# A change to a kernel

A Trainium2 kernel in raw Bass. Each change is traced through the code before it is run; then its result is given, and at the end why.

## The inputs

From the reference program:

~~~python
kernel_name = 'mk_gnn_resnorm_d4_gnn_r32_2d9e6f'
~~~

The reference program's inputs, by name, type and shape:

~~~text
x: float32 [50000, 48]
src: int32 [50000]
dst: int32 [50000]
edge_attr_40: float32 [50000, 40]
edge_weight: float32 [50000]
edge_weight1: float32 [50000, 1]
node_type_119: int32 [50000]
node_vec: float32 [50000]
L1_gnn_W1: float32 [48, 40]
L1_gnn_b1: float32 [48]
L1_gnn_W2: float32 [48, 48]
L1_gnn_b2: float32 [48]
L1_gnn_emb: float32 [119, 32]
L1_gnn_adaptW: float32 [32, 32]
L1_gnn_gamma: float32 [48]
L1_gnn_beta: float32 [48]
L2_gnn_W: float32 [48, 48]
L2_gnn_b: float32 [48]
L3_gnn_W: float32 [48, 48]
L3_gnn_b: float32 [48]
L3_gnn_gamma: float32 [48]
L3_gnn_beta: float32 [48]
~~~

## The kernel

This version passes the check below. Parts that the changes do not touch are left out, as marked.

~~~python
import concourse.bass as bass
from concourse import mybir
from contextlib import ExitStack
F32 = mybir.dt.float32
I32 = mybir.dt.int32
BF16 = mybir.dt.bfloat16
FP16 = mybir.dt.float16
ALU = mybir.AluOpType
ACT = mybir.ActivationFunctionType
AX = mybir.AxisListType
P = 128
N = 50000
H = 48
GE = 32
R = 40
NEL = 119
T = 392
FULL = N // P
REST = N - FULL * P
U = 8
IT = T // U
Q = 4
W = 4
SEGS = [(0, 17, 2), (17, 34, 3), (34, IT, 4)]
TA = T + W
C0 = H + 1
C1 = H + 2
K0 = H + GE
K1 = H + GE + 1
TABLES = 4
CH = 14
NC = T // CH
BIG = 2.0 ** 120
KEY = 2.0 ** 100
PARTS = 3
EPS = 1e-5
AW = 6568
PI = 3.141592653589793
class Tally:
    def __init__(self, sem):
        self.sem, self.base, self.per, self.it, self.k = sem, 0, 0, 0, 0
    def value(self):
        return self.base + self.k + (self.it * self.per if self.per else 0)
    def add(self, ins, n=1):
        ins.then_inc(self.sem, n)
        self.k += n
        return self.value()
    def turn(self, it, per):
        if not self.per:
            self.base += self.k
        self.it, self.per, self.k = it, per, 0
    def close(self, turns):
        self.base += turns * self.per
        self.per, self.it, self.k = 0, 0, 0
class Own:
    def __init__(self, eng, sem):
        self.eng, self.sem, self.k = eng, sem, 0
    def value(self):
        return self.k
    def add(self, ins):
        ins.then_inc(self.sem, 1)
        self.k += 1
        return self.k
    def renew(self):
        if self.k:
            self.eng.wait_ge(self.sem, self.k)
            self.eng.sem_clear(self.sem)
            self.k = 0
def is_reg(v):
    return not isinstance(v, int)
def wait(eng, sem, v):
    if is_reg(v) or v > 0:
        eng.wait_ge(sem, v)
def turns(eng, n, body):
    body(0)
    with eng.Fori(1, n - 1) as i:
        body(i)
    body(n - 1)
def together(*chains):
    live = list(chains)
    while live:
        live = [c for c in live if next(c, live) is not live]
def segments(eng, body):
    for n, (a, b, w) in enumerate(SEGS):
        body(a, w, w)
        with eng.Fori(a + 1, b - 1) as i:
            body(i, w, w)
        body(b - 1, w, SEGS[n + 1][2] if n + 1 < len(SEGS) else None)
def build(nc, x, src, dst, attr, ew, ew1, ntype, nvec, W1, b1, W2, b2, emb, adaptW, gamma, beta,
          L2W, L2b, L3W, L3b, L3g, L3be, out):
    ctx = ExitStack()
    with ctx:
        def sb(name, shape, dt=F32):
            return ctx.enter_context(nc.sbuf_tensor(name, shape, dt))
        def sem(name):
            return ctx.enter_context(nc.semaphore(name))
        def dram(name, shape, dt=F32):
            return nc.dram_tensor(name, shape, dt, kind="Internal").ap()
# ... lines 99 to 101 left out
        tab3 = dram("tab3", (P * T, PARTS * H), BF16)
        aggs = [dram(f"agg{k}", (P * T + P, C1)) for k in range(TABLES)]
        rows_d = [dram(f"rows{a}", (T * P,)) for a in range(3)]
        srcemb = dram("srcemb", (P, T * GE))
# ... lines 106 to 110 left out
        X = sb("X", [P, T, H])
        ACC = sb("ACC", [P, TA * C0])
# ... lines 113 to 138 left out
        EU = wsm[0:NEL, 192:256]
# ... lines 140 to 150 left out
        RI = ACC[:, 0:1024].bitcast(I32).rearrange("p (a b e) -> p a b e", a=2, b=4)
        RF = ACC[:, 1024:3584].rearrange("p (a b e) -> p a b e", a=5, b=4)
# ... lines 153 to 157 left out
        def cut(n):
            nonlocal o
            o += n
            assert o <= AW, o
            return A1[:, o - n:o]
# ... lines 163 to 168 left out
        NS = 5
# ... lines 170 to 186 left out
        junk1 = prod[0][:, 0:P]
        zero = cut(U * C1)
        att = [ACC[:, 160 * s:160 * s + 160].rearrange("p (k c) -> p k c", k=Q) for s in range(2)]
        vse = [ACC[:, 320 + 128 * s:448 + 128 * s].rearrange("p (k c) -> p k c", k=Q) for s in range(2)]
        attT = [ACC[0:R, 600 + 512 * s:1112 + 512 * s] for s in range(2)]
        hid = [ACC[0:H + 1, 1700 + 512 * s:2212 + 512 * s] for s in range(2)]
        msg = [ACC[:, 2800 + 200 * s:3000 + 200 * s].rearrange("p (k c) -> p k c", k=Q) for s in range(2)]
        osum = [ACC[:, 3200 + 200 * s:3400 + 200 * s].rearrange("p (k c) -> p k c", k=Q) for s in range(2)]
        eqm = [ACC[:, 3600 + 512 * s:4112 + 512 * s].rearrange("p (k c) -> p k c", k=Q) for s in range(2)]
        uv = ACC[:, 4700:4828].rearrange("p (k c) -> p k c", k=Q)
        m1 = ACC[:, 4900:5092].rearrange("p (k c) -> p k c", k=Q)
# ... lines 198 to 203 left out
        NCOL = CH * H
# ... lines 205 to 209 left out
        sqrs = [sbuf_, ubuf]
        sums = [small, [A1[:, 5100 + 16 * a:5100 + 16 * a + CH] for a in range(8)]]
        mean0 = [A1[:, NCOL * a:NCOL * (a + 1)] for a in (4, 5)]
        exps0 = [A1[:, NCOL * a:NCOL * (a + 1)] for a in (6, 7)]
# ... lines 214 to 219 left out
        psum = ctx.enter_context(nc.psum_tensor("psum", [P, 8, 512], F32))
        CR = 52
        states = dram("states", (P * T + P, CR))
        statev = states[0:P * T, :].rearrange("(p j) c -> p (j c)", p=P)
        RA = A1[:, U * K1:U * K1 + 2800]
# ... lines 225 to 231 left out
        r_go, r_zero, r_init, r_ld, r_use, r_pl, r_x, r_ix, r_st, r_q, r_bk, r_lm, r_ex, r_w, r_mm, r_df, r_dx, \
            r_new, r_sc, r_dv, r_mf, r_mx = (sem("r_" + n) for n in (
                "go", "zero", "init", "ld", "use", "pl", "x", "ix", "st", "q", "bk", "lm", "ex", "w", "mm", "df",
                "dx", "new", "sc", "dv", "mf", "mx"))
        s_const = sem("s_const")
# ... lines 237 to 263 left out
        s_al = [sem(f"s_al{g}") for g in range(2)]
        s_at, s_ac, s_hd, s_si, s_gt, s_ms, s_eq, s_os, s_oc, s_sx, s_rs = (sem(n) for n in (
            "s_at", "s_ac", "s_hd", "s_si", "s_gt", "s_ms", "s_eq", "s_os", "s_oc", "s_sx", "s_rs"))
        s_sc = [sem(f"s_sc{k}") for k in range(U)]
        s_ld = [sem(f"s_ld{g}") for g in range(2)]
# ... lines 269 to 288 left out
        def in2(j):
            return is_reg(j) or 0 <= j < IT
        def pipeline(eng, body):
            for i in range(-2, 3):
                body(i)
            with eng.Fori(0, (IT - 5) // 2) as q:
                body(q * 2 + 3)
                body(q * 2 + 4)
            for i in range(IT - 2, IT + 2):
                body(i)
        block = ctx.enter_context(nc.Block())
        @block.sync
        def _(sp):
# ... lines 302 to 340 left out
            def load_z(m, s):
                n = min(U * P, N - U * P * (IT - 1)) if (not is_reg(m) and m == IT - 1) else U * P
                wait(sp, s_zo, m - 1)
                sp.dma_start(zb[s][:, 0:n], ntype[bass.ds(m * (U * P), n)].partition_broadcast(NEL)).then_inc(s_zl[s], 16)
            def store_z(m, s):
                sp.wait_ge(s_ze, m * 1 + 1)
                sp.wait_ge(s_zx, m * 1 + 1)
                sp.dma_start(tab0v[:, bass.ds(m * U, U), :], st0[s]).then_inc(s_zs[s], 16)
                sp.dma_start(tab1v[:, bass.ds(m * U, U), H:K1], stu[s]).then_inc(s_zs[s], 16)
# ... lines 350 to 361 left out
            def rows0(it):
                for g in range(2):
                    n = it * 2 + g
                    wait(sp, s_rdone, n - 1)
                    wait(sp, s_key, n * Q - Q)
                    for to, a in ((drow[g], 0), (lrow[g], 2)):
                        sp.dma_start(to, rows_d[a][bass.ds(n * (Q * P), Q * P)].partition_broadcast(P)).then_inc(s_rl[g], 16)
            def side0(it):
                for g in range(2):
                    for k in range(Q):
                        sp.wait_ge(s_ga[g * Q + k], it * 16 + 16)
                    sp.dma_start(srcemb[:, bass.ds(it * (U * GE) + g * Q * GE, Q * GE)].rearrange("p (k c) -> p k c", k=Q),
                                 gat[:, g * Q:(g + 1) * Q, H:K0]).then_inc(s_vs[g], 16)
                for k in range(TABLES):
                    sp.dma_start(aggv[k][:, bass.ds(it * (U * C1), U * C1)], zero[:, :]).then_inc(s_zero, 16)
            sp.wait_ge(s_rowd, 96)
            sp.wait_ge(s_acz, 1)
            for k in range(TABLES):
                sp.dma_start(aggs[k][P * T:P * T + P, :], zero[:, 0:C1]).then_inc(s_zero, 16)
            rows0(0)
            with sp.Fori(0, IT - 1) as it:
# ... lines 383 to 386 left out
            def out0(c):
                sp.wait_ge(s_n0, c * 1 + 1)
                sp.dma_start(tab1v[:, bass.ds(c * CH, CH), 0:H], X[:, bass.ds(c * CH, CH), :]).then_inc(s_t1, 16)
# ... lines 390 to 407 left out
            with sp.Fori(1, IT - 1) as it:
                load1(it)
            load1(IT - 1, True)
            for k in range(U):
                sp.wait_ge(s_sc[k], 16 * IT)
            def load_a(c, s):
                wait(sp, s_agg, c - 1)
                for k in range(TABLES):
                    sp.dma_start(aload[s][k], aggv[k][:, bass.ds(c * (CH * C1), CH * C1)]).then_inc(s_ld[s], 16)
            def store_a(c, s):
                sp.wait_ge(s_n1, c * 1 + 1)
                sp.dma_start(tab2v[:, bass.ds(c * CH, CH), :], stg[s].rearrange("p j b c -> p j (b c)")).then_inc(s_t2[s], 16)
# ... lines 420 to 429 left out
            def out2(it):
                sp.wait_ge(s_n2, it * 1 + 1)
                sp.dma_start(tab3v[:, bass.ds(it * U, U), :], stg[0][:, 0:U].rearrange("p j b c -> p j (b c)")).then_inc(s_t3, 16)
            turns(sp, IT, out2)
            residual(2)
            def out3(c):
                sp.wait_ge(s_n3, c * 1 + 1)
                sp.dma_start(out[bass.ds(c * (CH * P), CH * P), :].rearrange("(j p) c -> p j c", p=P),
                             X[:, bass.ds(c * CH, CH), :]).then_inc(s_out, 16)
# ... lines 439 to 447 left out
        def _(pool):
            own = Tally(s_pl)
            def link(ins):
                pool.wait_ge(s_pl, own.add(ins))
            def tick(v):
                if is_reg(v):
                    pool.sem_inc(s_tick)
# ... lines 455 to 458 left out
            link(pool.affine_select(out=tril[:, :], in_=tril[:, :], compare_op=ALU.is_gt, fill=0.0,
                                    base=0, pattern=[[-1, P]], channel_multiplier=1))
            link(pool.iota(iota[:, :], [[1, W * P]], base=0, channel_multiplier=0, allow_small_or_imprecise_dtypes=True))
            link(pool.iota(pcol[:, 6:7], [[1, 1]], base=0, channel_multiplier=1, allow_small_or_imprecise_dtypes=True))
            link(pool.iota(trash, [[1, 1]], base=P * T, channel_multiplier=1, allow_small_or_imprecise_dtypes=True))
            pool.memset(ones[:, :], 1.0).then_inc(s_const, 1)
            def gathers(table, to, index, it, g, free):
                free()
                pool.tensor_copy(idx[:, g, :], index[:, bass.ds(it * U + g * Q, Q)]).then_inc(s_pl, 1)
                own.k += 1
                pool.wait_ge(s_pl, own.value())
                tick(it)
                for k in range(Q):
                    pool.indirect_dma_start(to(g * Q + k), None, table[:, :],
                                            bass.IndirectOffsetOnAxis(ap=idx[:, g, k:k + 1], axis=0)).then_inc(s_ga[g * Q + k], 16)
# ... lines 474 to 488 left out
                        pool.indirect_dma_start(to, None, table[:, :],
                                                bass.IndirectOffsetOnAxis(ap=idx[:, 0, 0:1], axis=0)).then_inc(r_x, 16)
                        pool.wait_ge(r_ix, n + 1)
                        tick(i)
                        pool.indirect_dma_start(rst, None, states[:, :],
                                                bass.IndirectOffsetOnAxis(ap=idx[:, 1, 0:1], axis=0)).then_inc(r_st, 16)
                        pool.wait_ge(r_new, n + 1)
                        tick(i)
                        pool.indirect_dma_start(states[:, :], bass.IndirectOffsetOnAxis(ap=idxs[:, 0, 0:1], axis=0),
                                                rnew, None).then_inc(r_sc, 16)
                    turns(pool, T, body)
            pool.wait_ge(s_prep, 1)
            pool.wait_ge(s_zs[0], 32 * (IT // 2 + 1))
            pool.wait_ge(s_zs[1], 32 * (IT // 2))
            def free0(it, g):
                n = it * 2 + g
                if is_reg(it) or it > 0:
                    pool.wait_ge(s_vs[g], it * 16)
                    pool.wait_ge(s_sc0, n * 4 - 4)
                    for k in range(Q):
                        pool.wait_ge(s_ga[g * Q + k], it * 16)
                    tick(it)
            def body0(it):
                own.turn(it, 2)
                for g in range(2):
                    gathers(tab0, lambda k: gat[:, k, 0:K0], gsrc, it, g, lambda: free0(it, g))
            turns(pool, IT, body0)
            own.close(IT)
            residual(0, tab0)
            pool.wait_ge(s_t1, 16 * NC)
            pool.wait_ge(s_zero, 16 * TABLES * (IT + 1))
            def free1(it, g):
                n = it * 2 + g
                if is_reg(it) or it > 0:
                    pool.wait_ge(s_ms, n * 1 - 1)
                    for k in range(Q):
                        pool.wait_ge(s_ga[g * Q + k], it * 16 + 16 * IT)
                    tick(it)
            def scatter(it, g):
                n = it * 2 + g
                pool.wait_ge(s_oc, n * 1 + 1)
                pool.wait_ge(s_sx, n * 1 + 1)
                for k in range(Q):
                    wait(pool, s_sc[(1 - g) * Q + k], it * 16 + 16 * g)
                tick(it)
                for k in range(Q):
                    pool.indirect_dma_start(aggs[k][:, :], bass.IndirectOffsetOnAxis(ap=idxs[:, g, k:k + 1], axis=0),
                                            osum[g][:, k, :], None, compute_op=ALU.add).then_inc(s_sc[g * Q + k], 16)
            def body1(it, last=False):
                own.turn(it, 2)
                own.k = 1
                gathers(tab1, lambda k: gat[:, k, :], gdst, it, 1, lambda: free1(it, 1))
                scatter(it, 0)
                if not last:
                    own.turn(it + 1, 2)
                    gathers(tab1, lambda k: gat[:, k, :], gdst, it + 1, 0, lambda: free1(it + 1, 0))
                scatter(it, 1)
            own.turn(0, 2)
            gathers(tab1, lambda k: gat[:, k, :], gdst, 0, 0, lambda: None)
            body1(0)
            with pool.Fori(1, IT - 1) as it:
                body1(it)
            body1(IT - 1, True)
            own.close(IT)
            for layer in range(2):
                if layer == 0:
                    pool.wait_ge(s_t2[0], 16 * (NC // 2))
                    pool.wait_ge(s_t2[1], 16 * (NC // 2))
                else:
                    pool.wait_ge(s_t3, 16 * IT)
                def free2(it, g):
                    n = it * 2 + g
                    if is_reg(it) or it > 0:
                        pool.wait_ge(s_mm2[layer], n * 1 - 1)
                        for k in range(Q):
                            pool.wait_ge(s_ga[g * Q + k], it * 16 + 16 * IT * (2 + layer))
                        tick(it)
                def body2(it):
                    own.turn(it, 2)
                    for g in range(2):
                        gathers((tab2, tab3)[layer], lambda k: gatb[:, k].rearrange("p b c -> p (b c)"), gsrc, it, g, lambda: free2(it, g))
                turns(pool, IT, body2)
                own.close(IT)
                residual(1 + layer, (tab2, tab3)[layer])
        @block.scalar
        def _(act):
            def tick(v):
                if is_reg(v):
                    act.sem_inc(s_tick)
            def emb_out(m, s):
                act.wait_ge(s_zm, m * 1 + 1)
                if is_reg(m) or m > 1:
                    act.wait_ge(s_zs[s], 16 * (m - s))
                ps = psum[:, s, :].rearrange("p (t c) -> p t c", c=2 * GE)
                act.copy(st0[s][:, :, H:K0], ps[:, :, 0:GE])
                act.copy(stu[s][:, :, 0:GE], ps[:, :, GE:2 * GE]).then_inc(s_ze, 1)
            emb_out(0, 0)
            emb_out(1, 1)
# ... lines 587 to 598 left out
                    def body(i):
                        act.wait_ge(r_lm, i + 1)
                        act.activation(rw[:, H:H + 1], rc[6], ACT.Exp).then_inc(r_ex, 1)
                        act.wait_ge(r_df, i + 1)
                        act.activation(rd2, rd2, ACT.Exp).then_inc(r_dx, 1)
                    turns(act, T, body)
                    def merge(c):
                        act.wait_ge(r_mf, c + 1)
                        act.activation(rdf, rdf, ACT.Exp).then_inc(r_mx, 1)
                    turns(act, NC, merge)
            def keys0(it, g):
                n = it * 2 + g
                act.wait_ge(s_rl[g], it * 32 + 32)
                wait(act, s_rdone, n - 1)
                tick(it)
                for k in range(Q):
                    act.activation(keyd[g][:, k, :], drow[g][:, k * P:(k + 1) * P], ACT.Abs,
                                   bias=dcol[:, bass.ds(it * U + g * Q + k, 1)], scale=KEY).then_inc(s_key, 1)
            def factors0(it, g, W):
                act.wait_ge(s_df, it * 2 + g + 1)
                d = dif[:, g, :, 0:Q * W]
                n = (it * 2 + g) * 3
                act.activation(d[:, 1], d[:, 0], ACT.Relu).then_inc(s_dx, 1)
                act.wait_ge(s_dx, n + 1)
                act.activation(d[:, 0], d[:, 0], ACT.Relu, scale=-1.0).then_inc(s_dx, 1)
                act.wait_ge(s_dx, n + 2)
                act.activation(d, d, ACT.Exp, scale=-1.0).then_inc(s_dx, 1)
            def group0(it, g, W, after):
# ... lines 627 to 636 left out
                wait(act, s_mm, n - 1)
                act.copy(wpar[:, g * Q:(g + 1) * Q, 0, :], wrow[:, g * Q:(g + 1) * Q, :]).then_inc(s_hi, 1)
                if g:
                    factors0(it, 0, W)
# ... lines 641 to 645 left out
            def body0(it, w, after):
                before[0] = next((SEGS[n - 1][2] for n, (a, _, _) in enumerate(SEGS) if n and not is_reg(it) and a == it), None)
                group0(it, 0, w, after)
                group0(it, 1, w, after)
# ... lines 650 to 652 left out
            factors0(IT - 1, 1, SEGS[-1][2])
            residual(0)
            def norm(y, sq, sm, c, n=CH):
                act.wait_ge(s_cen, c + 1)
                act.activation(sq[:, 0:n * H], y[:, 0:n * H], ACT.Square).then_inc(s_sq, 1)
                act.wait_ge(s_var, c + 1)
                act.activation(sm[2][:, 0:n], sm[1][:, 0:n], ACT.Sqrt, bias=epsc, scale=1.0 / H).then_inc(s_std, 1)
            def nodes0(q, exps=True, norms=True):
                for s in range(2 if exps else 0):
                    c = q * 2 + s
                    act.wait_ge(s_y0, c + 1)
                    act.activation(exps0[s], mean0[s], ACT.Relu, scale=-1.0).then_inc(s_e0, 1)
                    act.wait_ge(s_e0, c * 2 + 1)
                    act.activation(exps0[s], exps0[s], ACT.Exp, scale=-1.0).then_inc(s_e0, 1)
                if norms:
                    norms2(q * 2 - 2, q * 2 - 1, sums0)
            def norms2(a, b, sums=sums):
                act.wait_ge(s_cen, a + 1)
                act.activation(sqrs[0], rows_[0], ACT.Square).then_inc(s_sq, 1)
                act.wait_ge(s_cen, b + 1)
                act.activation(sqrs[1], rows_[1], ACT.Square).then_inc(s_sq, 1)
                for sm, c in zip(sums, (a, b)):
                    act.wait_ge(s_var, c + 1)
                    act.activation(sm[2], sm[1], ACT.Sqrt, bias=epsc, scale=1.0 / H).then_inc(s_std, 1)
            nodes0(0, norms=False)
            with act.Fori(1, NC // 2) as q:
                nodes0(q)
            nodes0(NC // 2, exps=False)
            asked = Tally(s_ask)
            asked.base = 1
            def answer(o_, i_, f, **kw):
                asked.k += 1
                act.wait_ge(s_ask, asked.value())
                act.activation(o_, i_, f, **kw).then_inc(s_ans, 1)
            def group1(it, g):
                n = it * 2 + g
                act.wait_ge(s_at, n * 1 + 1)
                act.copy(attT[g], psum[0:R, g, :]).then_inc(s_ac, 1)
                act.wait_ge(s_hd, n * 1 + 1)
                act.activation(hid[g][0:H, :], psum[0:H, 2 + g, :], ACT.Silu, bias=b1c).then_inc(s_si, 1)
                act.wait_ge(s_os, n * 1 + 1)
                if is_reg(it) or it > 0:
                    for k in range(Q):
                        act.wait_ge(s_sc[g * Q + k], it * 16)
                act.copy(osum[g], psum[:, 6 + g, 0:Q * C1].rearrange("p (k c) -> p k c", k=Q)).then_inc(s_oc, 1)
            def body1(it):
                group1(it, 0)
                group1(it, 1)
            act.wait_ge(s_acz, 2)
            turns(act, IT, body1)
            def nodes1(q):
                c = q * 2
                for s in range(2):
                    act.wait_ge(s_deg, c + s + 1)
                    act.activation(sums[s][5], sums[s][4], ACT.Sqrt).then_inc(s_dst, 1)
                norms2(c * 2 + NC, c * 2 + NC + 1)
                norms2(c * 2 + NC + 2, c * 2 + NC + 3)
                for s in range(2):
                    act.wait_ge(s_pa, c + s + 1)
                    if is_reg(q) or q > 0:
                        act.wait_ge(s_t2[s], q * 16)
                    act.copy(stg[s][:, :, 0, :], v3(rows_[s])).then_inc(s_pb, 1)
                for s in range(2):
                    act.wait_ge(s_pc, c + s + 1)
                    act.copy(stg[s][:, :, 1, :], v3(rows_[s])).then_inc(s_pd, 1)
            def v3(b, n=CH):
                return b[:, 0:n * H].rearrange("p (j c) -> p j c", c=H)
            turns(act, NC // 2, nodes1)
            residual(1)
            answer(cj, tbuf[:, 0:T], ACT.Sqrt)
            answer(smax[:, 0:T], tbuf[:, 0:T], ACT.Sqrt)
            asked.base, asked.k = asked.base + asked.k, 0
            def nodes2(i):
                js = bass.ds((i - 2) * U, U)
                if in2(i - 2):
                    act.wait_ge(s_pa, i + NC - 1)
                    wait(act, s_t3, (i - 2) * 16)
                    tick(i)
                    act.copy(stg[0][:, 0:U, 0, :], acc[:, js, :]).then_inc(s_pb, 1)
                if in2(i + 1):
                    act.wait_ge(s_ntp, i + 2)
                    wait(act, s_nmm, i + 1)
                    act.copy(hT[0:2 * H, :], psum[0:2 * H, 0, :]).then_inc(s_ncp, 1)
                if in2(i - 2):
                    act.wait_ge(s_pc, i + NC - 1)
                    act.copy(stg[0][:, 0:U, 1, :], v3(pbuf, U)).then_inc(s_pd, 1)
                if in2(i - 1):
                    act.wait_ge(s_ntp2, i)
                    wait(act, s_nmm2, i - 1)
                    act.copy(hT2, psum[0:2 * H, 2, :]).then_inc(s_ncp2, 1)
                if in2(i):
                    norm(n2buf, sbuf_, sums[0], i + 3 * NC, U)
                    act.wait_ge(s_na2, i + 1)
                    tick(i)
                    act.copy(X[:, bass.ds(i * U, U), :], v3(x2buf, U)).then_inc(s_nx, 1)
            pipeline(act, nodes2)
            def squares3(q):
                for s in range(2):
                    c = q * 2 + s
                    act.wait_ge(s_bs, c + 1 + NC)
                    if is_reg(q) or q > 0:
                        act.wait_ge(s_bm, c - 1 + NC)
                    tick(c)
                    act.activation(v3(sqrs[s]), acc[:, bass.ds(c * CH, CH), :], ACT.Square).then_inc(s_bq, 1)
            turns(act, NC // 2, squares3)
            answer(ybuf[:, 0:H], tbuf[:, 0:H], ACT.Sqrt, bias=epsc, scale=1.0 / N)
            def nodes3(q):
                norms2(q * 2 + 3 * NC + IT, q * 2 + 3 * NC + IT + 1)
            turns(act, NC // 2, nodes3)
        @block.tensor
        def _(pe):
            tile = [slice(k * P, (k + 1) * P) for k in range(U)]
            def tick(v):
                if is_reg(v):
                    pe.sem_inc(s_tick)
            def residual(r):
                pe.wait_ge(s_flag, 3)
                more = pe.value_load(flag[0:1, 0:1], min_val=0, max_val=T * P)
                with pe.If(more > 0):
                    def body(i):
                        n = i + T * r
                        pe.wait_ge(r_q, n + 1)
                        tick(i)
                        mm = pe.matmul(psum[:, 0, 0:P], ones[:, :], rdk, start=True, stop=True)
                        if r == 0:
                            mm = pe.matmul(psum[:, 0, P:2 * P], ones[:, :], rdl, start=True, stop=True)
                        mm.then_inc(r_bk, 1)
                        pe.wait_ge(r_w, n + 1)
                        tick(i)
                        pe.matmul(psum[:, 1, 0:CR - 2], req, rw[:, 0:CR - 2], start=True, stop=True).then_inc(r_mm, 1)
                    turns(pe, T, body)
            pe.wait_ge(s_const, 1)
# ... lines 785 to 791 left out
            pe.wait_ge(s_cp, 1)
            pe.matmul(psum[0:NEL, 0, 0:GE], embT, adT, start=True, stop=True).then_inc(s_tp, 1)
            pe.wait_ge(s_rowf, 1)
            for a in range(5):
# ... lines 796 to 800 left out
            pe.wait_ge(s_flag, 1)
            pe.matmul(psum[:, 6, 0:T], ones[0:1, :], tmpc[0:1, :], start=True, stop=True).then_inc(s_bb, 1)
            pe.wait_ge(s_flag, 2)
            pe.transpose(psum[0:1, 7, 0:P], flagr[:, :], ident[:, :]).then_inc(s_bb, 1)
            def emb_mm(m, s):
                pe.wait_ge(s_zo, m * 1 + 1)
                wait(pe, s_ze, m - 1)
                for k in range(U):
                    mm = pe.matmul(psum[:, s, k * 2 * GE:(k + 1) * 2 * GE], zoh[s][:, tile[k]], EU, start=True, stop=True)
                mm.then_inc(s_zm, 1)
            emb_mm(0, 0)
            emb_mm(1, 1)
            with pe.Fori(1, IT // 2) as q:
                emb_mm(q * 2, 0)
                emb_mm(q * 2 + 1, 1)
            emb_mm(IT - 1, 0)
            def group0(it, g, W):
                n = it * 2 + g
                wait(pe, s_cmb, n - 1)
                pe.wait_ge(s_oh, n * Q + Q)
                pe.wait_ge(s_edge, n * 1 + 1)
                for k in range(Q):
                    for w in range(W):
                        at = (k * W + w) * NS
                        pe.matmul(psum[:, 4 + g, at:at + NS], oneh[:, g * Q + k, tile[w]], wst[:, g * Q + k, 0:NS],
                                  start=True, stop=True)
                pe.wait_ge(s_par, n * 1 + 1)
                for k in range(Q):
                    for w in range(W):
                        at = ((k % 2) * W + w) * C0
                        for b in range(PARTS):
                            mm = pe.matmul(psum[:, 2 * g + k // 2, at:at + C0], oneh[:, g * Q + k, tile[w]],
                                           wpar[:, g * Q + k, b, :], start=b == 0, stop=b == PARTS - 1)
                mm.then_inc(s_mm, 1)
            def body0(it, w, _):
                group0(it, 0, w)
                group0(it, 1, w)
            segments(pe, body0)
            residual(0)
            def group1(it, g):
                n = it * 2 + g
                pe.wait_ge(s_al[g], it * 48 + 48 if is_reg(it) or it < IT - 1 or g == 0 else it * 48 + 64)
                wait(pe, s_ac, n - 1)
                tick(it)
                for k in range(Q):
                    t = pe.transpose(psum[0:R, g, tile[k]], att[g][:, k, :], ident[:, :])
                t.then_inc(s_at, 1)
                pe.wait_ge(s_ac, n * 1 + 1)
                wait(pe, s_si, n - 1)
                tick(it)
                pe.matmul(psum[0:H, 2 + g, :], W1T, attT[g], start=True, stop=True).then_inc(s_hd, 1)
                pe.wait_ge(s_si, n * 1 + 1)
                wait(pe, s_ms, n - 1)
                for k in range(Q):
                    mm = pe.matmul(psum[:, 4 + g, k * H:(k + 1) * H], hid[g][:, tile[k]], W2T, start=True, stop=True)
                mm.then_inc(s_gt, 1)
                pe.wait_ge(s_ms, n * 1 + 1)
                pe.wait_ge(s_eq, n * 1 + 1)
                wait(pe, s_oc, n - 1)
                for k in range(Q):
                    mm = pe.matmul(psum[:, 6 + g, k * C1:(k + 1) * C1], eqm[g][:, k, :], msg[g][:, k, :], start=True, stop=True)
                mm.then_inc(s_os, 1)
            def body1(it):
                group1(it, 0)
                group1(it, 1)
            pe.wait_ge(s_acz, 2)
            turns(pe, IT, body1)
            def sum1(q):
                for s in range(2):
                    pe.wait_ge(s_ld[s], q * 64 + 64)
                    if is_reg(q) or q > 0:
                        pe.wait_ge(s_sum, q * 2 + s - 1)
                    tick(q)
                    for h in range(2):
                        half = slice(h * CH // 2 * C1, (h + 1) * CH // 2 * C1)
                        for k in range(TABLES):
                            mm = pe.matmul(psum[:, 2 * s + h, 0:CH // 2 * C1], ident[:, :], aload[s][k][:, half],
                                           start=k == 0, stop=k == TABLES - 1)
                    mm.then_inc(s_agg, 1)
            turns(pe, NC // 2, sum1)
            for layer in range(2):
                def group2(it, g, W):
                    n = it * 2 + g
                    wait(pe, s_cm2[layer], n - 1)
                    for k in range(Q):
                        pe.wait_ge(s_oh2[layer], it * U + g * Q + k + 1)
                        pe.wait_ge(s_ga[g * Q + k], it * 16 + 16 + 16 * IT * (2 + layer))
                        for w in range(W):
                            at = ((k % 2) * W + w) * C0
                            if layer == 0:
                                pe.matmul(psum[:, 2 * g + k // 2, at + H:at + C0], oneh[:, g * Q + k, tile[w]],
                                          oneb[:, 0:1], start=True, stop=True)
                            for b in range(PARTS):
                                mm = pe.matmul(psum[:, 2 * g + k // 2, at:at + H], oneh[:, g * Q + k, tile[w]],
                                               gatb[:, g * Q + k, b, :], start=b == 0, stop=b == PARTS - 1)
                    mm.then_inc(s_mm2[layer], 1)
                def body2(it, w, _):
                    group2(it, 0, w)
                    group2(it, 1, w)
                segments(pe, body2)
                residual(1 + layer)
                if layer:
                    break
                def flip(buf, bank, done):
                    for k in range(U // 2):
                        t = pe.transpose(psum[0:2 * H, bank, tile[k]], buf[:, 2 * k * H:2 * (k + 1) * H], ident[:, :])
                    t.then_inc(done, 1)
                def times(to, wgt, bank, done):
                    for k in range(U // 2):
                        mm = pe.matmul(psum[:, bank, 2 * k * H:2 * (k + 1) * H], to[:, tile[k]], wgt, start=True, stop=True)
                    mm.then_inc(done, 1)
                def nodes2(i):
                    if in2(i + 1):
# ... lines 914 to 932 left out
            def colsum(bank, c, rows, first=False, last=False):
                for h in range(2):
                    mm = pe.matmul(psum[:, bank, 0:NCOL // 2], ones[:, :], rows(h), start=first and h == 0,
                                   stop=last and h == 1)
                return mm
            def sums3(c):
                pe.wait_ge(s_bs, c + 1)
                tick(c)
                colsum(0, c, lambda h: acc[:, bass.ds(c * CH + h * (CH // 2), CH // 2), :],
                       not is_reg(c) and c == 0, not is_reg(c) and c == NC - 1).then_inc(s_bm, 1)
            turns(pe, NC, sums3)
            def squares3(q):
                for s in range(2):
                    c = q * 2 + s
                    pe.wait_ge(s_bq, c + 1)
                    colsum(1, c, lambda h: sqrs[s][:, h * NCOL // 2:(h + 1) * NCOL // 2],
                           not is_reg(c) and c == 0, not is_reg(c) and c == NC - 1).then_inc(s_bm, 1)
            turns(pe, NC // 2, squares3)
        @block.vector
        def _(dve):
            own = Own(dve, s_dv)
            V = nc.vector
            def link(ins):
                dve.wait_ge(s_dv, own.add(ins))
            def note(ins):
                own.add(ins)
            def tick(v):
                if is_reg(v):
                    dve.sem_inc(s_tick)
            def sync():
                dve.wait_ge(s_dv, own.value())
# ... lines 964 to 1060 left out
                    def link(ins):
                        dve.wait_ge(r_dv, mine.add(ins))
# ... lines 1063 to 1151 left out
            def bases(i, n):
                _, js = nc.values_load_multi_w_load_instructions(
                    base[0:1, bass.ds(i, n)], engines=[mybir.EngineType.DVE], min_val=0, max_val=T - 1,
                    skip_runtime_bounds_check_because="the preparation clamps the nodes that they come from to 0 .. N - 1")
                return list(js)
            def need(v):
                dve.wait_ge(s_dv, v)
            def onehot0(it, g, k, W):
                i = it * U + g * Q + k
                V.tensor_scalar(oneh[:, g * Q + k, 0:W * P], iota[:, 0:W * P], relc[:, bass.ds(i, 1)], None,
                                ALU.is_equal).then_inc(s_oh, 1)
            def maximum0(it, g, k):
                i = it * U + g * Q + k
                dve.wait_ge(s_key, i + 1)
                tick(it)
                return own.add(V.tensor_tensor_reduce(
                    out=junk[:, k, :], in0=lrow[g][:, k * P:(k + 1) * P], in1=keyd[g][:, k, :], scale=1.0,
                    scalar=-BIG, op0=ALU.subtract, op1=ALU.max, accum_out=mloc[:, g, k:k + 1]))
# ... lines 1170 to 1278 left out
            def body0(it, w, after):
                first = not is_reg(it) and it == 0
                own.renew()
                if first:
                    before = None
                else:
                    bw = w if is_reg(it) else next((SEGS[n - 1][2] for n, (a, _, _) in enumerate(SEGS) if n and a == it), w)
                    before = (it - 1, 1, bw)
                js = bases(it * U - Q, 2 * Q) if before else [None] * Q + bases(0, Q)
                step0(it, 0, w, (it, 1, w), before, js[0:Q])
                step0(it, 1, w, (it + 1, 0, after) if after else None, (it, 0, w), js[Q:2 * Q])
                own.renew()
# ... lines 1291 to 1328 left out
            def v3(b, n=CH):
                return b[:, 0:n * H].rearrange("p (j c) -> p j c", c=H)
            def bc(v, n=CH):
                return v[:, 0:n].unsqueeze(2).to_broadcast([P, n, H])
            def vec(v, n=CH):
                return v.unsqueeze(1).to_broadcast([P, n, H])
            ans = Tally(s_ans)
            ans.base = 1
            def ask(ins):
                ins.then_inc(s_ask, 1)
                ans.k += 1
                dve.wait_ge(s_ans, ans.value())
# ... lines 1341 to 1361 left out
            def step(ins):
                return own.add(ins)
# ... lines 1364 to 1376 left out
                v = step(V.scalar_tensor_tensor(v3(u), v3(u), -1.0, X[:, js, :], ALU.add, ALU.add))
                yield
                need(v)
                while norm_done and norm_done[0] < 2:
                    yield
                need(v)
                step(V.scalar_tensor_tensor(rows_[s], y, 0.0, u, ALU.max, ALU.add))
            def norm0(c, s, norm_done):
                yield from norm(rows_[s], sqrs[s], sums0[s], X[:, bass.ds(c * CH, CH), :], c)
                dve.sem_inc(s_n0)
                norm_done[0] += 1
            def nodes0(q, elu=True, norms=True):
                done = [0]
                if not norms:
                    together(elu0(0, 0, None), elu0(1, 1, None))
                elif elu:
                    together(elu0(q * 2, 0, done), elu0(q * 2 + 1, 1, done),
                             norm0(q * 2 - 2, 0, done), norm0(q * 2 - 1, 1, done))
                else:
                    together(norm0(q * 2 - 2, 0, done), norm0(q * 2 - 1, 1, done))
                own.renew()
            for g in range(2):
                dve.wait_ge(s_vs[g], 16 * IT)
            dve.wait_ge(s_zero, 16 * TABLES * (IT + 1))
            nodes0(0, norms=False)
            with dve.Fori(1, NC // 2) as q:
                nodes0(q)
            nodes0(NC // 2, elu=False)
            link(V.tensor_scalar(dtra, gsrc[:, :], trash, None, ALU.subtract))
            note(V.scalar_tensor_tensor(dtra, scol, 0.0, dtra, ALU.is_ge, ALU.mult))
            note(V.memset(hid[0], 1.0))
            note(V.memset(hid[1], 1.0))
            for g in range(2):
                note(V.memset(msg[g][:, :, H + 1], 1.0))
            sync()
            dve.sem_inc(s_acz)
            def group1(it, g):
                n = it * 2 + g
                sl = [slice(k * P, (k + 1) * P) for k in range(Q)]
                dve.wait_ge(s_al[g], it * 48 + 48 if is_reg(it) or it < IT - 1 or g == 0 else it * 48 + 64)
                wait(dve, s_os, n - 1)
                for k in range(Q):
                    i = it * U + g * Q + k
                    note(V.tensor_scalar(eqm[g][:, k, :], drow[g][:, sl[k]], scol[:, bass.ds(i, 1)], None, ALU.is_equal))
                sync()
                dve.sem_inc(s_eq)
                for k in range(Q):
                    link(V.tensor_tensor_reduce(out=junk1, in0=eqm[g][:, k, :], in1=tril[:, :], scale=1.0, scalar=0.0,
                                                op0=ALU.mult, op1=ALU.add, accum_out=rank[:, g, k:k + 1]))
                link(V.scalar_tensor_tensor(idf, rank[:, g, :], 0.0, dtra[:, bass.ds(it * U + g * Q, Q)], ALU.is_equal, ALU.mult))
                if is_reg(it) or it > 0:
                    for k in range(Q):
                        dve.wait_ge(s_sc[g * Q + k], it * 16)
                V.tensor_scalar(idxs[:, g, :], idf, trash, None, ALU.add).then_inc(s_sx, 1)
                gg = gat[:, g * Q:(g + 1) * Q, :]
                for k in range(Q):
                    dve.wait_ge(s_ga[g * Q + k], it * 16 + 16 + 16 * IT)
                if is_reg(it):
                    dve.sem_inc(s_tick)
                note(V.tensor_tensor(qmu, ecol[:, bass.ds(it * U + g * Q, Q)], gg[:, :, H + GE], ALU.mult))
                link(V.tensor_tensor(uv, gg[:, :, H:H + GE], vse[g], ALU.mult))
                link(V.tensor_reduce(adp, uv, AX.X, ALU.add))
                dve.sem_inc(s_rs)
                dve.wait_ge(s_gt, n * 1 + 1)
                link(V.tensor_tensor(m1, psum[:, 4 + g, 0:Q * H].rearrange("p (k c) -> p k c", k=Q),
                                     adp.unsqueeze(2).to_broadcast([P, Q, H]), ALU.add))
                link(V.tensor_tensor(m2, m1, gg[:, :, 0:H], ALU.mult))
                note(V.tensor_copy(msg[g][:, :, H], gg[:, :, H + GE]))
                link(V.tensor_tensor(msg[g][:, :, 0:H], m2, qmu.unsqueeze(2).to_broadcast([P, Q, H]), ALU.mult))
                dve.sem_inc(s_ms)
            def body1(it):
                own.renew()
                group1(it, 0)
                group1(it, 1)
                own.renew()
            turns(dve, IT, body1)
            def chain1(q, s):
                c = q * 2 + s
                y, sq, sm = rows_[s], sqrs[s], sums[s]
                js = bass.ds(c * CH, CH)
                t = psum[:, 2 * s:2 * s + 2, 0:CH // 2 * C1].rearrange("p h (j c) -> p h j c", c=C1)
                def halves(v):
                    return v.rearrange("p (h j) -> p h j", h=2)
# ... lines 1460 to 1495 left out
            def nodes1(q):
                own.renew()
                together(chain1(q, 0), chain1(q, 1))
                own.renew()
# ... lines 1500 to 1503 left out
            def edges(layer):
                def produce(it, g, W):
                    n = it * 2 + g
                    if is_reg(it) or it > 0:
                        dve.wait_ge(s_mm2[layer], n * 1 - 1)
                    for k in range(Q):
                        i = it * U + g * Q + k
                        V.tensor_scalar(oneh[:, g * Q + k, 0:W * P], iota[:, 0:W * P], relc[:, bass.ds(i, 1)], None,
                                        ALU.is_equal).then_inc(s_oh2[layer], 1)
                def combine(it, g, W, js):
                    n = it * 2 + g
                    dve.wait_ge(s_mm2[layer], n * 1 + 1)
                    for k in range(Q):
                        C = C0 if layer == 0 else H
                        a = acc0[:, bass.ds(js[k], W), 0:C]
                        at = (k % 2) * W * C0
                        ps = psum[:, 2 * g + k // 2, at:at + W * C0].rearrange("p (w c) -> p w c", c=C0)[:, :, 0:C]
                        link(V.tensor_tensor(a, a, ps, ALU.add))
                    dve.sem_inc(s_cm2[layer])
                def body(it, w, after):
                    own.renew()
                    produce(it, 1, w)
                    js = bases(it * U, U)
                    combine(it, 0, w, js[0:Q])
                    if after is not None:
                        produce(it + 1, 0, after)
                    combine(it, 1, w, js[Q:U])
                    own.renew()
# ... lines 1532 to 1543 left out
            def rows2(j):
                js = bass.ds(j * U, U)
                y, z = v3(r2buf, U), v3(zbuf2, U)
                v = step(V.tensor_scalar(sums[1][7][:, 0:U], acc0[:, js, H], 0.0, None, ALU.is_equal))
                yield
                need(v)
                v = step(V.tensor_tensor(z, X[:, js, :], bc(sums[1][7], U), ALU.mult))
                yield
                wait(dve, s_ntp, j)
# ... lines 1553 to 1573 left out
            def norm2(j):
# ... lines 1575 to 1582 left out
                dve.sem_inc(s_nrd)
                yield from norm(n2buf, sbuf_, sums[0], v3(x2buf, U), j + 3 * NC, U,
                                free=lambda: wait(dve, s_ntp2, j))
                dve.sem_inc(s_na2)
            def nodes2(i):
                together(*([norm2(i)] if in2(i) else []), *([table3(i - 2)] if in2(i - 2) else []),
                         *([rows2(i + 2)] if in2(i + 2) else []))
                own.renew()
# ... lines 1591 to 1594 left out
            def zero3(c, v):
                need(v)
                if not is_reg(c) and c == NC - 1:
                    note(V.tensor_scalar(acc[:, FULL, :], acc[:, FULL, :], valid, None, ALU.mult))
                    link(V.memset(acc[:, FULL + 1:T, :], 0.0))
                dve.sem_inc(s_bs)
            def scale3(c):
                a = acc[:, bass.ds(c * CH, CH), :]
                v = step(V.tensor_tensor(a, a, bc(smax[:, bass.ds(c * CH, CH)]), ALU.mult))
                yield
                need(v)
                v = step(V.tensor_tensor(a, a, vec(vecs[2]), ALU.add))
                yield
                zero3(c, v)
            def center3(c):
                a = acc[:, bass.ds(c * CH, CH), :]
                v = step(V.tensor_tensor(a, a, vec(mean3), ALU.subtract))
                yield
                zero3(c, v)
            def pairs3(chain):
                own.renew()
                with dve.Fori(0, NC // 2 - 1) as q:
                    together(chain(q * 2), chain(q * 2 + 1))
                    own.renew()
                together(chain(NC - 2), chain(NC - 1))
# ... lines 1620 to 1628 left out
            def chain3(c, s):
# ... lines 1630 to 1640 left out
                need(v)
                yield from norm(rows_[s], sqrs[s], sums[s], X[:, js, :], c + 3 * NC + IT)
                dve.sem_inc(s_n3)
            def nodes3(q):
                own.renew()
                together(chain3(q * 2, 0), chain3(q * 2 + 1, 1))
                own.renew()
            turns(dve, NC // 2, nodes3)
_INS = ['x', 'src', 'dst', 'edge_attr_40', 'edge_weight', 'edge_weight1', 'node_type_119', 'node_vec',
        'L1_gnn_W1', 'L1_gnn_b1', 'L1_gnn_W2', 'L1_gnn_b2', 'L1_gnn_emb', 'L1_gnn_adaptW', 'L1_gnn_gamma',
        'L1_gnn_beta', 'L2_gnn_W', 'L2_gnn_b', 'L3_gnn_W', 'L3_gnn_b', 'L3_gnn_gamma', 'L3_gnn_beta']
def kernel(**inputs):
# ... lines 1653 to 1658 left out
    for name in _INS:
        a = _np.ascontiguousarray(inputs[name])
        arrays[f"in_{name}_dram"] = a
        args.append(nc.dram_tensor(f"in_{name}_dram", a.shape, _mybir.dt.from_np(a.dtype), kind="ExternalInput").ap())
    args.append(nc.dram_tensor("out_0_dram", (N, H), F32, kind="ExternalOutput").ap())
# ... lines 1664 to 1667 left out
~~~

## The check

Each version is built for the chip and then run in the instruction-level simulator with its race detector on. The run must end, and the outputs must be finite and agree with the reference within bounds. A version can fail by a data race, a semaphore race, a deadlock, NaN or inf, wrong values, a read of memory that it has not written, or a refusal by the build. The simulator fills memory that was never written with NaN and refuses most reads of bytes that still belong to an earlier tile.

## Change 1, to the kernel above

~~~diff
--- before.py
+++ after.py
@@ -526,12 +526,15 @@
                     tick(it)
             def scatter(it, g):
                 n = it * 2 + g
-                pool.wait_ge(s_oc, n * 1 + 1)
+                pool.wait_ge(s_oc, n * 2 + 1)
                 pool.wait_ge(s_sx, n * 1 + 1)
                 for k in range(Q):
                     wait(pool, s_sc[(1 - g) * Q + k], it * 16 + 16 * g)
                 tick(it)
                 for k in range(Q):
+                    if k == Q // 2:
+                        pool.wait_ge(s_oc, n * 2 + 2)
+                        tick(it)
                     pool.indirect_dma_start(aggs[k][:, :], bass.IndirectOffsetOnAxis(ap=idxs[:, g, k:k + 1], axis=0),
                                             osum[g][:, k, :], None, compute_op=ALU.add).then_inc(s_sc[g * Q + k], 16)
             def body1(it, last=False):
@@ -690,11 +693,14 @@
                 act.copy(attT[g], psum[0:R, g, :]).then_inc(s_ac, 1)
                 act.wait_ge(s_hd, n * 1 + 1)
                 act.activation(hid[g][0:H, :], psum[0:H, 2 + g, :], ACT.Silu, bias=b1c).then_inc(s_si, 1)
-                act.wait_ge(s_os, n * 1 + 1)
+                act.wait_ge(s_os, n * 2 + 1)
                 if is_reg(it) or it > 0:
                     for k in range(Q):
                         act.wait_ge(s_sc[g * Q + k], it * 16)
-                act.copy(osum[g], psum[:, 6 + g, 0:Q * C1].rearrange("p (k c) -> p k c", k=Q)).then_inc(s_oc, 1)
+                sums = psum[:, 6 + g, 0:Q * C1].rearrange("p (k c) -> p k c", k=Q)
+                act.copy(osum[g][:, 0:Q // 2], sums[:, 0:Q // 2]).then_inc(s_oc, 1)
+                act.wait_ge(s_os, n * 2 + 2)
+                act.copy(osum[g][:, Q // 2:Q], sums[:, Q // 2:Q]).then_inc(s_oc, 1)
             def body1(it):
                 group1(it, 0)
                 group1(it, 1)
@@ -856,10 +862,11 @@
                 mm.then_inc(s_gt, 1)
                 pe.wait_ge(s_ms, n * 1 + 1)
                 pe.wait_ge(s_eq, n * 1 + 1)
-                wait(pe, s_oc, n - 1)
+                wait(pe, s_oc, n * 2 - 2)
                 for k in range(Q):
                     mm = pe.matmul(psum[:, 6 + g, k * C1:(k + 1) * C1], eqm[g][:, k, :], msg[g][:, k, :], start=True, stop=True)
-                mm.then_inc(s_os, 1)
+                    if k % 2:
+                        mm.then_inc(s_os, 1)
             def body1(it):
                 group1(it, 0)
                 group1(it, 1)
@@ -1414,7 +1421,7 @@
                 n = it * 2 + g
                 sl = [slice(k * P, (k + 1) * P) for k in range(Q)]
                 dve.wait_ge(s_al[g], it * 48 + 48 if is_reg(it) or it < IT - 1 or g == 0 else it * 48 + 64)
-                wait(dve, s_os, n - 1)
+                wait(dve, s_os, n * 2 - 2)
                 for k in range(Q):
                     i = it * U + g * Q + k
                     note(V.tensor_scalar(eqm[g][:, k, :], drow[g][:, sl[k]], scol[:, bass.ds(i, 1)], None, ALU.is_equal))
~~~

### Trace

1. The hunks in order.
- Pool `scatter`: the first wait on `s_oc` becomes `n * 2 + 1`; a second wait `n * 2 + 2` and a `tick(it)` stand before the DMA with k = 2. Touches `s_oc`, `s_tick`, reads of `osum[g][:, k, :]`.
- ACT `group1`: the wait on `s_os` becomes `n * 2 + 1`; the single copy out of bank `6 + g` is split into k = 0..1 and k = 2..3, with a wait `s_os >= n * 2 + 2` between; each copy increments `s_oc`. A local name `sums` is added.
- PE `group1`: the wait on `s_oc` becomes `n * 2 - 2`; `s_os` is incremented on the matmuls with k = 1 and k = 3.
- DVE `group1`: the wait on `s_os` becomes `n * 2 - 2`.

2. Counts of `s_os` and `s_oc`. IT = 392 // 8 = 49, so n = it * 2 + g runs 0..97. PE increments `s_os` under `if k % 2:`, twice per group: after group n it holds 2n + 2, and 196 at the end. ACT increments `s_oc` once per copy, also 2n + 2 after group n. ACT's waits for n = 0 are 1 and 2, for n = 1 are 3 and 4, for n = 50 are 101 and 102, for n = 97 are 195 and 196. Pool's waits on `s_oc` take the same values. Each is reached by the matching increment of the same group. The increment sits on the matmul itself, and the Trainium skill's page "TensorE: Matmul & The Clock Gate" states that matmuls start and end in program order, so value 2n + 1 means k = 0 and k = 1 are complete. The arithmetic is consistent.

3. Can anything block for ever? PE waits in group n for `s_oc >= 2n - 2`, the second copy of group n - 2 (2(n - 2) + 2). That copy needs `s_os >= 2n - 2`, which PE's group n - 2 supplied earlier in its own stream. Pool's second wait needs ACT's second copy of group n, which needs PE's k = 3 of group n; PE's k = 3 depends on `s_ms`, `s_eq` and `s_oc` of no later group and on no scatter of group n. ACT's `s_sc[g * Q + k] >= it * 16` refers to trip it - 1. No cycle is formed by the new waits.

4. PE overwriting bank `6 + g` while an older copy still reads it. Group n - 2 is the previous user of the same bank. For n = 0 the value is -2 and for n = 1 it is 0; `wait` skips both, since `v > 0` fails. For n = 2 (bank 6) the wait is 2: both copies of group 0. For n = 3 (bank 7) it is 4: both copies of group 1. For n = 97 it is 192 = 2 * 95 + 2. The line `wait(pe, s_oc, n * 2 - 2)` therefore covers both halves of the older read.

5. DVE overwriting `eqm[g]`, which all four matmuls of group n - 2 read as the stationary operand. `wait(dve, s_os, n * 2 - 2)` gives 2 for n = 2, 4 for n = 3, 192 for n = 97, in each case the increment on k = 3 of group n - 2. The later write of `msg[g]` follows this same wait in the DVE stream, so it is covered too.

6. `osum[g]` between ACT and Pool. Its view is 200 columns as Q = 4 rows of 50, matching C1 = 50. The first copy writes columns 0..99, the second 100..199. Scatter DMAs k = 0, 1 read columns 0..99 after `s_oc >= 2n + 1`; k = 2, 3 read 100..199 after `s_oc >= 2n + 2`, by the added `if k == Q // 2:` wait. In the other direction, ACT waits on all four `s_sc[g * Q + k] >= it * 16` before the first copy, and the second copy comes later in the same stream, so both writes follow the scatters of trip it - 1. The two neighbouring ACT copies write disjoint bytes and neither reads what the other writes. Value 2n + 2 needs both increments whatever their order, and the Trainium skill's page "PSUM — Partial Sum Buffer" describes the ScalarE queue as strict FIFO for value 2n + 1.

7. The name `sums` and operand legality. The assignment is inside `group1`, so it is local there; `nodes1` reads the outer `sums`, and `norms2(a, b, sums=sums)` bound its default earlier. Both slices `sums[:, 0:2]` and `sums[:, 2:4]` are fp32 PSUM reads by ScalarE of shape [128, 2, 50], at byte offsets 0 and 400, into SBUF slices of equal shape. The bytes read are written by matmuls k = 0, 1 and k = 2, 3 before the respective waits pass. The extra `tick(it)` increments `s_tick`, on which no printed line waits.

8. The first ACT copy against the remaining matmuls. All four matmuls write `psum[:, 6 + g, k * C1:(k + 1) * C1]`: columns 0..49, 50..99, 100..149, 150..199 of one bank, on all 128 partitions. For n = 0: PE issues k = 0, k = 1 (`s_os` becomes 1), k = 2, k = 3 (`s_os` becomes 2) with no wait between them. ACT passes `act.wait_ge(s_os, n * 2 + 1)` at value 1, skips the `s_sc` waits because it = 0, and runs `act.copy(osum[g][:, 0:Q // 2], sums[:, 0:Q // 2])`, reading columns 0..99 of bank 6 on all four quadrants. Is this read ordered against the writes of k = 2 and k = 3 to columns 100..199 of bank 6? ACT has waited only for value 1. PE's only wait on `s_oc` stands before the loop and concerns group n - 2, skipped here. No line orders the two in either direction. The Trainium skill's page "PSUM — Partial Sum Buffer" states that a TensorE write and a ScalarE read on the same bank and quadrant collide even at disjoint columns, and that PSUM must be guarded by bank and quadrant rather than by address. The old code waited for the increment on k = 3, which kept ACT out of the bank until PE had finished.

9. Later trips. For n = 1 the same holds in bank 7 at value 3. For n = 50 ACT waits for 101 and then for scatters of trip 24, which say nothing about k = 2, 3 of group 50. For n = 97 the wait is 195, again one short of the bank's last write. The missing order is present in all 98 groups. The `start=True` of k = 2 clears bits and not data, so columns 0..99 keep their values; the fault is the unordered bank access itself.

10. Weighing. Counts, reuse of `eqm`, `msg`, `osum` and the bank across trips all close, and no deadlock appears. The one open finding is step 8: an ACT read of bank `6 + g` unordered with two PE writes into that bank, first met at it = 0, g = 0, before any output is affected by wrong values. The forecast is a PSUM bank conflict reported as a data race.

Verdict before the run: it fails with a data race (chance of passing: 10 in 100).

### Result

The version failed with a data race.

~~~text
PsumBankConflict: PSUM bank conflict (core 0): Activation READ(psum) and the earlier PE WRITE(psum) both use PSUM bank 6, partitions 0-31, and nothing orders them: the earlier instruction is PE instruction #5074 and engine Activation is only synchronized with PE instructions through #5072.
Prior Instruction I-4188 :  PE Matmult out=[dt.float32@psum_set+3222:[[4096, 128], [1, 50]]] in=[dt.float32@ACC_set+2950:[[19404, 128], [1, 50]], dt.float32@ACC_set+3984:[[19404, 128], [1, 128]]] start_tensor_calc=True stop_tensor_calc=True tile_size=(128, 128) tile_position=(0, 0)  update:S[s_os]++1
Current Instruction I-2536 : ACT TensorCopy wait:S[s_os]>=1 out=[dt.float32@ACC_set+3200:[[19404, 128], [1, 100]]] in=[dt.float32@psum_set+3072:[[4096, 128], [1, 100]]]  update:S[s_oc]++1
~~~

## Trying a fix

Step 8 found this. PE #5074 is likely the bank 6 matmul k = 2, and ACT's copy, released at `s_os` value 1, is ordered only through #5072. PE must wait for the first copy, `s_oc` value `n * 2 + 1`, before k = 2; all eight banks are in use.

~~~diff
--- before.py
+++ after.py
@@ -865,4 +865,6 @@
                 wait(pe, s_oc, n * 2 - 2)
                 for k in range(Q):
+                    if k == Q // 2:
+                        pe.wait_ge(s_oc, n * 2 + 1)
                     mm = pe.matmul(psum[:, 6 + g, k * C1:(k + 1) * C1], eqm[g][:, k, :], msg[g][:, k, :], start=True, stop=True)
                     if k % 2:
~~~

PE's k = 2 and 3 now follow the first copy, and the second copy follows k = 3, so bank 6 + g alternates. The new wait could deadlock, but the first copy needs only `s_os` value 2n + 1, already supplied, and scatters of trip it - 1, which need nothing of group n. No count changes. The remaining risk is a fault the first report hid, such as an overlap around Pool's split scatter. Chance of passing: 90 in 100.

The patched version passed the check.

The pass confirms that one wait between k = 1 and k = 2 is enough order for this bank in the check, which reported no second fault; it was not run on a chip. The patch cures the fault and gives up the overlap of the first copy with k = 2 and 3. "likely the bank 6 matmul k = 2" is false: column 150 is k = 3. "PE must wait" is too strong: bank `g` is idle from `s_ac >= n + 1` until the transposes of group n + 2, so k = 2 and 3 could write there if those transposes also waited for the second copy.

## Why change 1 failed

The rule is the one cited in step 8: a TensorE write and a ScalarE read in one bank and quadrant collide even at disjoint columns. A chip is exposed whenever they overlap, with status 1004 and mostly wrong reads (not run). Before the change `s_os` rose only on the group's last matmul, which kept ACT out of the bank until PE had finished.

The trace in hindsight. Step 8 decided it, and it holds: it listed k = 2 and k = 3 as unordered with the first copy, and the message names one of the two. The remark on `s_tick` in step 7 did not bear on the outcome. The trace named no second fault. The failing run stopped at the conflict, so a run bears out the closures of steps 3 to 6 only in the patched version, which keeps the same counts and adds one wait.

To carry over. When one completion increment after a group of matmuls is split so that ScalarE or VectorE starts evacuating early, check that the part read and the part TensorE still writes lie in different PSUM banks or quadrants, or that TensorE waits for the read before it writes on; disjoint columns are not enough. If a half moves to another bank, that bank's later writers on another engine that share a quadrant with the new read need to be ordered after it.
